# A change to a kernel

A Trainium2 kernel in raw Bass. Each change is traced through the code before it is run; then its result is given, and at the end why.

## The kernel

This version passes the check below. Parts that the changes do not touch are left out, as marked.

~~~python
import concourse.bass as bass
from concourse import mybir
from concourse.alu_op_type import AluOpType as ALU
from contextlib import ExitStack
def bass_preln_gnn(
    nc: bass.Bass,
    x: bass.AP,
    src: bass.AP,
    dst: bass.AP,
    edge_attr: bass.AP,
    msg_w1: bass.AP,
    msg_b1: bass.AP,
    msg_w2: bass.AP,
    msg_b2: bass.AP,
    upd_w1: bass.AP,
    upd_b1: bass.AP,
    upd_w2: bass.AP,
    upd_b2: bass.AP,
    out: bass.AP,
):
    f32 = mybir.dt.float32
    bf16 = mybir.dt.bfloat16
    i32 = mybir.dt.int32
    ACT = mybir.ActivationFunctionType
    AX = mybir.AxisListType
    NODES, D = x.shape
    EDGES, DE = edge_attr.shape
    EPS = 1e-5
    P = 128
    T = 16
    GN = P * T
    C = 4
    GE = P * C
    Q = T // 4
    G = -(-NODES // GN)
    LAST = G - 1
    R = 4
    QV = 2
    TV = 9
    assert 2 * DE == P and C == 4 and T == 16 and 8 < TV < 12
    assert G == -(-EDGES // GE) and LAST % R == 0
    NODE_LAST = NODES - GN
    EDGE_LAST = EDGES - GE
    CARRY_LAST = EDGE_LAST - 1 - (LAST - 1) * GE
    FAR = 1 << 20
    SQD = float(D) ** 0.5
    NT = T + 2 * C
    LN = 11
    NE = 6
    SB = 10
    SW = EDGES // SB
    FLAT = 4 * SW + (4 + SB) * GE + 2
    assert SW * SB == EDGES
    ctx = ExitStack()
    with ctx:
        def sb(name, shape, dt=f32):
            return ctx.enter_context(nc.sbuf_tensor(name, shape, dt))
        def ps(name):
            return ctx.enter_context(nc.psum_tensor(name, [P, 512], f32))
        def sem(name):
            return ctx.enter_context(nc.semaphore(name))
        mask_dram = nc.dram_tensor("mask_dram", [G, GE], bf16, kind="Internal").ap()
        src_sorted = nc.dram_tensor("src_sorted", [EDGES, 1], i32, kind="Internal").ap()
        dst_sorted = nc.dram_tensor("dst_sorted", [EDGES, 1], i32, kind="Internal").ap()
        erow_dram = nc.dram_tensor("erow_dram", [G * GE, D], f32, kind="Internal").ap()
        attr_sorted = nc.dram_tensor("attr_sorted", [EDGES, DE], f32, kind="Internal").ap()
# ... lines 67 to 71 left out
        c2_hi, c2_mid, c2_lo = (sb(n, [3, D], bf16) for n in ("c2_hi", "c2_mid", "c2_lo"))
        c2_rest, c2_rest2, c2_sum, c2_sum2 = (sb(n, [3, D]) for n in ("c2_rest", "c2_rest2", "c2_sum", "c2_sum2"))
        c2_parts = sb("c2_parts", [3, 4, D], bf16)
        ones3 = sb("ones3", [3, P], bf16)
        c2_rows = sb("c2_rows", [P, D])
        ident = sb("ident", [P, P])
        ones = sb("ones", [P, 1])
        pad = sb("pad", [1, 2])
        xin = [sb(f"xin{s}", [P, T, D]) for s in range(R)]
        y = [sb(f"y{s}", [P, T, D]) for s in range(2)]
        hT = [sb(f"hT{s}", [D, 512]) for s in range(2)]
        uT = [sb(f"uT{q}", [D, 4, P]) for q in range(Q)]
        xs = [sb(f"xs{s}", [P, C, D]) for s in range(2)]
        xd = [sb(f"xd{s}", [P, C, D]) for s in range(R)]
        ys = [sb(f"ys{s}", [P, C, D]) for s in range(2)]
        yd = [sb(f"yd{s}", [P, C, D]) for s in range(2)]
        ea = [sb(f"ea{s}", [P, C, DE]) for s in range(2)]
        mask = [sb(f"mask{s}", [P, GE], bf16) for s in range(2)]
        run = [sb(f"run{s}", [D, GE]) for s in range(2)]
        hsT, hdT, eaT = sb("hsT", [D, GE]), sb("hdT", [D, GE]), sb("eaT", [DE, GE])
        zT, mT, preT, ueT = sb("zT", [D, GE]), sb("mT", [D, GE]), sb("preT", [D, GE]), sb("ueT", [D, C, P])
# ... lines 93 to 100 left out
        DEXT = FLAT - GE - 2
# ... lines 102 to 107 left out
        far_flag = sb("far_flag", [G, 1])
        sf, df, wf = hsT[0:G, :], hdT[0:G, :], zT[0:G, :]
        same_next, bad = mT[0:G, :], preT[0:G, :]
        bad_sum = sb("bad_sum", [G, 2])
        mrow = sb("mrow", [G, GE], bf16)
        in_idx, out_idx = sb("in_idx", [P, G, 2, C], i32), sb("out_idx", [P, G, C], i32)
        g_idx = [sb(f"g_idx{s}", [P, 2, C], i32) for s in range(R)]
        o_idx = [sb(f"o_idx{s}", [P, C], i32) for s in range(R)]
        rank_col, src_col, dst_col = (o_idx[0][0:G, n:n + 1] for n in range(3))
        flags = sb("flags", [1, 2], i32)
        bT = [ps("bT0"), ps("bT1")]
        bP = [ps("bP0"), ps("bP1")]
        bO = [ps("bO0"), ps("bO1")]
        bM, bE = ps("bM"), ps("bE")
        s_x = [sem(f"s_x{s}") for s in range(R)]
        s_ea = [sem(f"s_ea{s}") for s in range(2)]
        s_src = [sem(f"s_src{s}") for s in range(2)]
        s_store = [sem(f"s_store{s}") for s in range(R)]
        s_erow = [sem(f"s_erow{s}") for s in range(R)]
        s_scat, s_back = sem("s_scat"), sem("s_back")
        s_w, s_dext, s_srow, s_mstore = sem("s_w"), sem("s_dext"), sem("s_srow"), sem("s_mstore")
        s_fill, s_ident, s_iota = sem("s_fill"), sem("s_ident"), sem("s_iota")
        s_idc, s_bad = sem("s_idc"), sem("s_bad")
        s_sorted_keys = sem("s_sorted_keys")
        s_flag_ps, s_flag = sem("s_flag_ps"), sem("s_flag")
        s_mrow, s_idf, s_idx_ps, s_idx = sem("s_mrow"), sem("s_idf"), sem("s_idx_ps"), sem("s_idx")
        s_w2t_ps, s_w2t, s_v_ps, s_v = sem("s_w2t_ps"), sem("s_w2t"), sem("s_v_ps"), sem("s_v")
        s_ln = sem("s_ln")
        s_root = sem("s_root")
        s_tiles_stats = sem("s_tiles_stats")
        s_y = sem("s_y")
        s_ye = sem("s_ye")
        s_y2, s_y3 = sem("s_y2"), sem("s_y3")
        s_rows = sem("s_rows")
        v_c2 = sem("v_c2")
        s_c2 = sem("s_c2")
        p_hT, p_ea, p_hs, p_hd = sem("p_hT"), sem("p_ea"), sem("p_hs"), sem("p_hd")
        p_pre, p_z, p_m, p_pree, p_out, p_oute = (sem(n) for n in ("p_pre", "p_z", "p_m", "p_pree", "p_out", "p_oute"))
        a_hT, a_ea, a_hs, a_hd, a_u, a_z, a_m, a_ue = (sem(n) for n in ("a_hT", "a_ea", "a_hs", "a_hd", "a_u", "a_z", "a_m", "a_ue"))
        v_run, v_pree, v_out, v_oute = sem("v_run"), sem("v_pree"), sem("v_out"), sem("v_oute")
        v_init = sem("v_init")
        r_blk, r_step, r_rank, r_row, r_scat, r_dma = (sem(n) for n in ("r_blk", "r_step", "r_rank", "r_row", "r_scat", "r_dma"))
        r_iota, r_col = sem("r_iota"), sem("r_col")
        s_gi, s_oi = sem("s_gi"), sem("s_oi")
        dst_blk = flat[0:G, 0:SW].bitcast(i32)
        pos_blk = flat[0:G, SW:2 * SW]
        cmp_a, cmp_b = flat[0:G, 2 * SW:3 * SW], flat[0:G, 3 * SW:4 * SW]
        base_f = 4 * SW
        own = flat[0:G, base_f:base_f + GE]
        own_b = flat[0:G, base_f + GE:base_f + 2 * GE]
# ... lines 158 to 160 left out
        def wait(eng, s, count):
            if not (isinstance(count, int) and count <= 0):
                eng.wait_ge(s, count)
        def filled(i, k, slots):
            return (R // slots) * i + k // slots + 1
        def node_rows(t, base):
            return t[bass.ds(base, GN), :].rearrange("(p t) d -> p t d", t=T)
        def attr_rows(t, base):
            return t[bass.ds(base, GE), :].rearrange("(p c) d -> p c d", c=C)
        def col(v):
            return v.rearrange("(n a) -> n a", a=1)
        W_LOADS = 11 * 16
        def plus_c2(eng, t):
            n = t.shape[1]
            return eng.tensor_tensor(out=t, in0=t, in1=c2_rows[:, :].rearrange("p (a d) -> p a d", a=1).to_broadcast([P, n, D]),
                                     op=ALU.add)
        block = ctx.enter_context(nc.Block())
        @block.sync
        def _(sp):
            def load_x(base, s):
                sp.dma_start(xin[s][:, :, :], node_rows(x, base)).then_inc(s_x[s], 16)
            def load_keys(d):
                mid = bass.AP(tensor=d.tensor, offset=d.offset + GE - 1, ap=[[GE, LAST - 1], [1, GE + 2]])
                sp.dma_start(dext[1:LAST, :], mid).then_inc(s_dext, 16)
                sp.dma_start(dext[0:1, 1:GE + 2], d[0:GE + 1].rearrange("(a n) -> a n", a=1)).then_inc(s_dext, 16)
                sp.dma_start(dext[LAST:G, 0:GE + 1], d[EDGE_LAST - 1:EDGES].rearrange("(a n) -> a n", a=1)).then_inc(s_dext, 16)
            def load_src(v):
                sp.dma_start(srow[0:LAST, :], v[0:LAST * GE].rearrange("(g n) -> g n", n=GE)).then_inc(s_srow, 16)
                sp.dma_start(srow[LAST:G, :], v[EDGE_LAST:EDGES].rearrange("(g n) -> g n", n=GE)).then_inc(s_srow, 16)
# ... lines 190 to 201 left out
                def attr_column(c):
                    rest = edge_attr[0:LAST * GE, :].rearrange("(g n) d -> g n d", n=GE)[:, c, :]
                    sp.dma_start(attr_row[0:LAST, :], rest).then_inc(r_row, 16)
                    sp.dma_start(attr_row[LAST:G, :], edge_attr[bass.ds(c + EDGE_LAST, 1), :]).then_inc(r_row, 16)
# ... lines 206 to 222 left out
            def load_edges(g, base, s):
                m = mask_dram[bass.ds(g, 1), :].rearrange("a n -> (a n)")
                sp.dma_start(mask[s][:, :], m.partition_broadcast(P)).then_inc(s_ea[s], 16)
                with sp.If(unsorted != 0):
                    sp.dma_start(ea[s][:, :, :], attr_rows(attr_sorted, base)).then_inc(s_ea[s], 16)
                with sp.If(unsorted == 0):
                    sp.dma_start(ea[s][:, :, :], attr_rows(edge_attr, base)).then_inc(s_ea[s], 16)
            load_edges(0, 0, 0)
            load_edges(1, GE, 1)
            def step(i, k):
                g = R * i + k
                static = isinstance(g, int)
                if not static or g + 3 <= LAST:
                    if not static or g > 0:
                        sp.wait_ge(s_store[(k - 1) % R], 16 * filled(i, k - 1, R))
                    load_x(NODE_LAST if static and g + 3 == LAST else (g + 3) * GN, (k + 3) % R)
                if not static or g + 2 <= LAST:
                    sp.wait_ge(p_ea, g + 1)
                    sp.wait_ge(v_run, g + 1)
                    load_edges(g + 2, EDGE_LAST if static and g + 2 == LAST else (g + 2) * GE, k % 2)
                sp.wait_ge(v_out, Q * (g + 1))
                sp.dma_start(node_rows(out, g * GN), xin[k % R][:, :, :]).then_inc(s_store[k % R], 16)
            def last_step():
                k = LAST % R
                last_before = (LAST - 1) % R
                sp.wait_ge(s_store[last_before], 16 * filled(0, LAST - 1, R))
                for q in range(Q):
                    sp.wait_ge(v_out, Q * LAST + q + 1)
                    sp.dma_start(node_rows(out, NODE_LAST)[:, 4 * q:4 * q + 4, :],
                                 xin[k][:, 4 * q:4 * q + 4, :]).then_inc(s_store[k], 16)
            for k in range(R):
                step(0, k)
            with sp.Fori(1, LAST // R - 1) as i:
                for k in range(R):
                    step(i, k)
            for k in range(R):
                step(LAST // R - 1, k)
            last_step()
            for k in range(R):
                sp.wait_ge(s_store[k], 16 * (LAST // R + Q * (k == 0)))
        @block.gpsimd
        def _(pool):
            def carry_wait(n=0):
                pool.tensor_tensor(out=pad[:, n:n + 1], in0=ident[0:1, 0:1], in1=ident[0:1, 0:1], op=ALU.add)
            pool.memset(dext[:, 0:1], -1).then_inc(s_fill, 1)
            pool.memset(dext[:, GE + 1:GE + 2], FAR).then_inc(s_fill, 1)
            pool.iota(gidx[:, :], pattern=[[0, 1]], base=0, channel_multiplier=1).then_inc(s_iota, 1)
            pool.memset(ident[:, :], 0.0).then_inc(s_ident, 1)
            pool.memset(ones[:, :], 1.0).then_inc(s_ident, 1)
            pool.wait_ge(s_ident, 2)
            pool.affine_select(out=ident[:, :], in_=ident[:, :], compare_op=ALU.not_equal, fill=1.0,
# ... lines 274 to 277 left out
            with pool.If(unsorted != 0):
                pool.iota(pos_blk, pattern=[[1, SW]], base=0, channel_multiplier=0,
                          allow_small_or_imprecise_dtypes=True).then_inc(r_iota, 1)
                pool.iota(own, pattern=[[1, GE]], base=0, channel_multiplier=0,
                          allow_small_or_imprecise_dtypes=True).then_inc(r_iota, 1)
                pool.wait_ge(r_rank, 1)
                pool.wait_ge(s_srow, 32)
                with pool.Fori(0, GE) as c:
                    pool.wait_ge(r_row, (c + 1) * 32)
                    pool.tensor_copy(rank_col, rank[:, bass.ds(c, 1)]).then_inc(r_col, 1)
                    pool.tensor_copy(src_col, srow[:, bass.ds(c, 1)]).then_inc(r_col, 1)
                    pool.tensor_copy(dst_col, dext[:, bass.ds(c + 1, 1)]).then_inc(r_col, 1)
                    pool.wait_ge(r_col, 3 * (c + 1))
                    carry_wait()
                    off = bass.IndirectOffsetOnAxis(rank_col, 0)
                    pool.indirect_dma_start(attr_sorted, off, attr_row, None).then_inc(r_scat, 16)
                    pool.indirect_dma_start(src_sorted, off, src_col, None).then_inc(r_scat, 16)
                    pool.indirect_dma_start(dst_sorted, off, dst_col, None).then_inc(r_scat, 16)
                    pool.wait_ge(r_scat, (c + 1) * 48)
                    carry_wait(1)
            def indices(g, r):
                pool.tensor_copy(g_idx[r][:, :, :], in_idx[:, bass.ds(g, 1), :, :].rearrange("p a n c -> p (a n) c")).then_inc(s_gi, 1)
            def gather(n, t, s, r):
                for c in range(C):
                    pool.indirect_dma_start(t[:, c, :], None, x,
                                            bass.IndirectOffsetOnAxis(g_idx[r][:, n, c:c + 1], 0)).then_inc(s_src[s], 16)
            def row_indices(g, s):
                pool.tensor_copy(o_idx[s][:, :], out_idx[:, g, :]).then_inc(s_oi, 1)
                pool.wait_ge(s_oi, g + 1)
                carry_wait()
            def scatter(s, done):
                for c in range(C):
                    pool.indirect_dma_start(out, bass.IndirectOffsetOnAxis(o_idx[s][:, c:c + 1], 0),
                                            xd[s][:, c, :], None,
                                            bounds_check=NODES - 1, oob_is_err=False).then_inc(done, 16)
            pool.wait_ge(s_idx, 2)
            indices(0, 0)
            indices(1, 1)
            pool.wait_ge(s_gi, 2)
            for k in range(2):
                gather(0, xs[k], k, k)
                gather(1, xd[k], k, k)
            pool.wait_ge(s_idx, 3)
            pool.wait_ge(s_w, W_LOADS)
            pool.wait_ge(s_flag, 2)
            late = pool.value_load(flags[0:1, 1:2])
            def step(i, k):
                g = R * i + k
                static = isinstance(g, int)
                if not static or g + 2 <= LAST:
                    indices(g + 2, (k + 2) % R)
                    pool.wait_ge(s_ye, 2 * g + 1)
                    pool.wait_ge(s_gi, g + 3)
                    carry_wait()
                    gather(0, xs[k % 2], k % 2, (k + 2) % R)
                    if not static or g >= 2:
                        pool.wait_ge(s_erow[(k - 2) % R], C * 16 * filled(i, k - 2, R))
                pool.wait_ge(s_ye, 2 * (g + 1))
                plus_c2(pool, xd[k % R][:, :, :]).then_inc(s_rows, 1)
                if not static or g + 2 <= LAST:
                    gather(1, xd[(k + 2) % R], k % 2, (k + 2) % R)
                if not static or g > 0:
                    p = (k - 1) % R
                    pool.wait_ge(v_oute, g)
                    pool.wait_ge(s_store[p], 16 * filled(i, k - 1, R))
                    row_indices(g - 1, p)
                    with pool.If(late == 0):
                        scatter(p, s_erow[p])
                    with pool.If(late != 0):
                        for c in range(C):
                            pool.dma_start(erow_dram[bass.ds((g - 1) * GE + c * P, P), :],
                                           xd[p][:, c, :]).then_inc(s_erow[p], 16)
            for k in range(R):
                step(0, k)
            with pool.Fori(1, LAST // R - 1) as i:
                for k in range(R):
                    step(i, k)
            for k in range(R):
                step(LAST // R - 1, k)
            step(LAST // R, 0)
            pool.wait_ge(v_oute, G)
            row_indices(LAST, 0)
            pool.wait_ge(s_store[0], 16 * (LAST // R + Q))
            for k in range(R):
                pool.wait_ge(s_erow[k], C * 16 * (LAST // R))
            scatter(0, s_scat)
            pool.wait_ge(s_scat, 16 * C)
            with pool.If(late != 0):
                with pool.Fori(0, LAST) as g:
                    pool.tensor_copy(o_idx[0][:, :], out_idx[:, g, :]).then_inc(s_oi, 1)
                    for c in range(C):
                        pool.dma_start(xd[0][:, c, :], erow_dram[bass.ds(g * GE + c * P, P), :]).then_inc(s_back, 16)
                    pool.wait_ge(s_back, 16 * C * (g + 1))
                    pool.wait_ge(s_oi, G + g + 1)
                    carry_wait()
                    scatter(0, s_scat)
                    pool.wait_ge(s_scat, 16 * C * (g + 2))
                    carry_wait(1)
        @block.scalar
        def _(act):
            def relu_scaled(o, i):
                return nc.scalar.activation(o, i, ACT.Relu, scale=SQD)
            def norm_tiles(s, r, js):
                for j in js:
                    last = nc.scalar.activation(y[s][:, j, :], xin[r][:, j, :], ACT.Identity,
                                                scale=rstd[s][:, j:j + 1], bias=shift[s][:, j:j + 1])
                    if j == 3 * T // 4 - 1:
                        last.then_inc(s_y2, 1)
                    if j == T - 1:
                        last.then_inc(s_y3, 1)
            def norm_edges(s, r, js):
                for j in js:
                    t, tile, k = (xs[s], ys, j) if j < C else (xd[r], yd, j - C)
                    last = nc.scalar.activation(tile[s][:, k, :], t[:, k, :], ACT.Identity,
                                                scale=rstd[s][:, T + j:T + j + 1], bias=shift[s][:, T + j:T + j + 1])
                    if k == C - 1:
                        last.then_inc(s_ye, 1)
            act.wait_ge(s_dext, 48)
            for t, v in ((W2, msg_w2), (U1b, upd_w1[D:2 * D, :]), (b2, col(msg_b2)), (b1, col(msg_b1)), (c1, col(upd_b1)),
                         (W1a, msg_w1[0:D, :]), (W1b, msg_w1[D:D + DE, :]), (U1a, upd_w1[0:D, :]), (U2, upd_w2),
                         (c2, upd_b2.partition_broadcast(3)), (c2_rows, upd_b2.partition_broadcast(P))):
                act.dma_start(t[:, :], v).then_inc(s_w, 16)
            def root(chain, j=slice(0, NT)):
                act.wait_ge(s_ln, LN * chain + 6)
                nc.scalar.activation(st_root[:, j], st_v[:, j], ACT.Sqrt).then_inc(s_root, 1)
# ... lines 403 to 405 left out
            act.wait_ge(s_v_ps, 1)
            nc.scalar.activation(V[:, :], bE[:, 0:D], ACT.Copy).then_inc(s_v, 1)
            nc.scalar.activation(vb[:, :], bE[:, D:D + 1], ACT.Copy).then_inc(s_v, 1)
            act.wait_ge(s_v, 2)
            act.wait_ge(s_w, W_LOADS)
            act.wait_ge(p_hT, 1)
            relu_scaled(hT[0][:, :], bT[0][:, :]).then_inc(a_hT, 1)
# ... lines 413 to 417 left out
            def evac_u(g, k):
                act.wait_ge(p_pre, Q * g + k + 1)
                nc.scalar.activation(uT[k][:, :, :].rearrange("d c p -> d (c p)"), bP[0][:, :], ACT.Relu,
                                     bias=c1[:, 0:1]).then_inc(a_u, 1)
# ... lines 422 to 474 left out
        @block.vector
        def _(dve):
            nc.vector.memset(run[1][:, :], 0.0).then_inc(v_init, 1)
            nc.vector.memset(ones3[:, :], 1.0).then_inc(v_init, 1)
            def stats(r, js):
                for j in js:
                    t, k = (xin[r], j) if j < T else (xs[r % 2], j - T) if j < T + C else (xd[r], j - T - C)
                    last = nc.vector.bn_stats(st[:, j, :], t[:, k, :])
                return last
            dve.wait_ge(s_dext, 48)
            dve.wait_ge(s_fill, 2)
            nc.vector.tensor_tensor(out=bad[:, :], in0=d_cur, in1=d_next, op=ALU.is_gt).then_inc(s_idc, 1)
            dve.wait_ge(s_idc, 1)
            nc.vector.reduce_sum(bad_sum[:, 0:1], bad[:, :], axis=AX.X).then_inc(s_bad, 1)
            dve.wait_ge(s_flag_ps, 1)
            nc.vector.tensor_copy(flags[0:1, 0:1], bE[0:1, 0:1]).then_inc(s_flag, 1)
            dve.wait_ge(s_flag, 1)
            unsorted = dve.value_load(flags[0:1, 0:1])
            with dve.If(unsorted != 0):
                dve.wait_ge(r_iota, 2)
                dve.wait_ge(s_iota, 1)
                nc.vector.tensor_copy(df[:, :], d_cur).then_inc(r_dma, 1)
                nc.vector.tensor_scalar(bound[:, :], gidx[:, :], float(GE), float(EDGE_LAST), ALU.mult, ALU.min).then_inc(r_dma, 1)
                dve.wait_ge(r_dma, 2)
                nc.vector.tensor_scalar(own, own, bound[:, 0:1], None, ALU.add).then_inc(r_dma, 1)
                dve.wait_ge(r_dma, 3)
                for b in range(SB):
# ... lines 502 to 504 left out
                    def count_column(c):
                        n = c * 4 + b * 4 * GE
                        wait(dve, r_step, n)
                        nc.vector.tensor_scalar(cmp_a, dst_blk, df[:, bass.ds(c, 1)], 32768.0, ALU.subtract, ALU.mult).then_inc(r_step, 1)
                        dve.wait_ge(r_step, n + 1)
                        nc.vector.scalar_tensor_tensor(out=cmp_b, in0=cmp_a, scalar=own_b[:, bass.ds(c, 1)], in1=pos_blk,
                                                       op0=ALU.subtract, op1=ALU.add).then_inc(r_step, 1)
                        dve.wait_ge(r_step, n + 2)
                        nc.vector.tensor_scalar(cmp_a, cmp_b, 0.0, None, ALU.is_lt).then_inc(r_step, 1)
                        dve.wait_ge(r_step, n + 3)
                        nc.vector.reduce_sum(part[:, b, bass.ds(c, 1)], cmp_a, axis=AX.X).then_inc(r_step, 1)
# ... lines 516 to 524 left out
            V_ = nc.vector
# ... lines 526 to 529 left out
            def index_table(n, t, bank):
                dve.wait_ge(s_idx_ps, n + 1)
                V_.tensor_copy(t.rearrange("p g c -> p c g"),
                               bank[:, 0:C * G].rearrange("p (c g) -> p c g", c=C)).then_inc(s_idx, 1)
            index_table(0, in_idx[:, :, 0, :], bT[0])
            index_table(1, in_idx[:, :, 1, :], bT[1])
            V_.tensor_scalar(bound[:, :], gidx[:, :], float(GN), float(GN), ALU.mult, ALU.add).then_inc(s_idc, 1)
            V_.tensor_scalar(lastg[:, :], gidx[:, :], float(LAST), float(FAR), ALU.is_equal, ALU.mult).then_inc(s_idc, 1)
            dve.wait_ge(s_idc, 4)
            V_.tensor_scalar(bound[:, :], bound[:, :], float(NODE_LAST), lastg[:, 0:1], ALU.min, ALU.add).then_inc(s_idc, 1)
            dve.wait_ge(s_idf, 2)
            V_.scalar_tensor_tensor(out=wf[:, :], in0=same_next[:, :], scalar=float(FAR), in1=df[:, :],
                                    op0=ALU.mult, op1=ALU.add).then_inc(s_idf, 1)
            dve.wait_ge(s_idc, 5)
            V_.tensor_scalar(bad[:, :], df[:, :], bound[:, 0:1], None, ALU.is_ge).then_inc(s_idc, 1)
            dve.wait_ge(s_idc, 6)
            V_.reduce_sum(bad_sum[:, 1:2], bad[:, :], axis=AX.X).then_inc(s_bad, 1)
            index_table(2, out_idx[:, :, :], bP[0])
            dve.wait_ge(s_flag_ps, 2)
            V_.tensor_copy(flags[0:1, 1:2], bO[1][0:1, 0:1]).then_inc(s_flag, 1)
            def ln_variance(chain, s, j=slice(0, NT)):
                n = LN * chain
                dve.wait_ge(s_tiles_stats, 1 if j.stop == T else 2 * chain)
                V_.tensor_tensor(out=st_dif[:, j], in0=st[:, j, 1], in1=st[:, j, 4], op=ALU.subtract).then_inc(s_ln, 1)
                V_.scalar_tensor_tensor(out=st_q[:, j], in0=st[:, j, 2], scalar=float(D) * EPS, in1=st[:, j, 5],
                                        op0=ALU.add, op1=ALU.add).then_inc(s_ln, 1)
                V_.tensor_tensor(out=st_sum[:, j], in0=st[:, j, 1], in1=st[:, j, 4], op=ALU.add).then_inc(s_ln, 1)
                dve.wait_ge(s_ln, n + 1)
                V_.tensor_tensor(out=st_dd[:, j], in0=st_dif[:, j], in1=st_dif[:, j], op=ALU.mult).then_inc(s_ln, 1)
                dve.wait_ge(s_ln, n + 3)
                V_.tensor_scalar(mean[s][:, j], st_sum[:, j], 0.5, None, ALU.mult).then_inc(s_ln, 1)
                dve.wait_ge(s_ln, n + 4)
                V_.scalar_tensor_tensor(out=st_v[:, j], in0=st_dd[:, j], scalar=float(D) / 4, in1=st_q[:, j],
                                        op0=ALU.mult, op1=ALU.add).then_inc(s_ln, 1)
            def ln_inverse(chain, j=slice(0, NT)):
                dve.wait_ge(s_root, chain + 1)
                V_.reciprocal(st_r[:, j], st_root[:, j]).then_inc(s_ln, 1)
            def ln_newton1(chain, j=slice(0, NT)):
                dve.wait_ge(s_ln, LN * chain + 7)
                V_.scalar_tensor_tensor(out=st_dd[:, j], in0=st_r[:, j], scalar=-0.5, in1=st_r[:, j],
                                        op0=ALU.mult, op1=ALU.mult).then_inc(s_ln, 1)
            def ln_newton2(chain, j=slice(0, NT)):
                dve.wait_ge(s_ln, LN * chain + 8)
                V_.tensor_tensor(out=st_q[:, j], in0=st_dd[:, j], in1=st_v[:, j], op=ALU.mult).then_inc(s_ln, 1)
            def ln_rstd(chain, s, j=slice(0, NT)):
                dve.wait_ge(s_ln, LN * chain + 9)
                V_.scalar_tensor_tensor(out=rstd[s][:, j], in0=st_q[:, j], scalar=1.5, in1=st_r[:, j],
                                        op0=ALU.add, op1=ALU.mult).then_inc(s_ln, 1)
            def ln_shift(chain, s, j=slice(0, NT)):
                dve.wait_ge(s_ln, LN * chain + 10)
                V_.scalar_tensor_tensor(out=shift[s][:, j], in0=mean[s][:, j], scalar=-1.0, in1=rstd[s][:, j],
                                        op0=ALU.mult, op1=ALU.mult).then_inc(s_ln, 1)
            def with_c2(g, r):
                dve.wait_ge(s_y, (Q - 1) * g + QV)
                dve.wait_ge(s_w, W_LOADS)
                plus_c2(nc.vector, xin[r][:, 0:4 * QV, :]).then_inc(v_c2, 1)
            def norm_tile(s, r, k):
                return V_.tensor_scalar(y[s][:, k, :], xin[r][:, k, :], mean[s][:, k:k + 1], rstd[s][:, k:k + 1],
                                        ALU.subtract, ALU.mult)
            def norm(g, r, q, start=None):
                s = r % 2
                start = 4 * q if start is None else start
                for k in range(start, min(4 * q + 4, TV)):
                    last = norm_tile(s, r, k)
                last.then_inc(s_y, 1)
# ... lines 595 to 637 left out
            def add_out(g, r, q):
                dve.wait_ge(p_out, Q * g + q + 1)
                if q == 0:
                    dve.wait_ge(v_c2, g + 1)
                if q >= 2:
                    dve.wait_ge((s_y2, s_y3)[q - 2], g + 1)
                o = xin[r][:, 4 * q:4 * q + 4, :].rearrange("p t d -> p (t d)")
                V_.tensor_tensor(out=o, in0=bO[q % 2][:, :], in1=o, op=ALU.add).then_inc(v_out, 1)
            def group(i, k):
                g, s = R * i + k, k % 2
                more = not isinstance(g, int) or g < LAST
                if more:
                    nxt = (k + 1) % R
                    dve.wait_ge(s_x[nxt], 16 * filled(i, k + 1, R))
                    dve.wait_ge(s_ln, LN * (g + 2))
                    stats(nxt, range(T)).then_inc(s_tiles_stats, 1)
                    dve.wait_ge(s_src[1 - s], 2 * C * 16 * filled(i, k + 1, 2))
                    stats(nxt, range(T, NT)).then_inc(s_tiles_stats, 1)
                    wait(dve, s_ye, 2 * g)
                    wait(dve, s_y, (Q - 1) * g)
                    wait(dve, s_y3, g)
                add_out(g, k % R, 0)
                if more:
                    ln_variance(g + 2, 1 - s)
                dve.wait_ge(a_m, g + 1)
                wait(dve, v_run, g)
                dve.wait_ge(s_ea[s], 32 * filled(i, k, 2))
                last_col = CARRY_LAST if isinstance(g, int) and g == LAST else GE - 1
                V_.tensor_tensor_scan(run[s][:, :], mask[s][:, :], mT[:, :], run[1 - s][:, last_col:last_col + 1],
                                      ALU.mult, ALU.add).then_inc(v_run, 1)
                if more:
                    ln_inverse(g + 2)
# ... lines 670 to 688 left out
                    norm(g + 1, (k + 1) % R, 2)
                    with_c2(g + 1, (k + 1) % R)
                add_out(g, k % R, 2)
                if not more:
                    add_out(g, k % R, 3)
                dve.wait_ge(p_oute, g + 1)
                dve.wait_ge(s_rows, g + 1)
                o = xd[k % R][:, :, :]
                V_.tensor_tensor(out=o, in0=bE[:, :].rearrange("p (c d) -> p c d", c=C), in1=o, op=ALU.add).then_inc(v_oute, 1)
                if more:
                    add_out(g, k % R, 3)
            dve.wait_ge(v_init, 1)
            for k in range(R):
# ... lines 702 to 707 left out
        def _(pe):
            mm = nc.tensor.matmul
            pe.wait_ge(s_ident, 3)
            pe.wait_ge(s_bad, 1)
            mm(bE[0:1, 0:1], bad_sum[:, 0:1], ones[0:G, 0:1], start=True, stop=True).then_inc(s_flag_ps, 1)
            for n, (t, bank) in enumerate(((sf, bT[0]), (df, bT[1]), (wf, bP[0]))):
                pe.wait_ge(s_idf, n + 1)
                for c in range(C):
                    last = nc.tensor.transpose(bank[:, c * G:(c + 1) * G],
                                               t[:, :].rearrange("g (p c) -> g c p", c=C)[:, c, :], ident[0:G, 0:G])
                last.then_inc(s_idx_ps, 1)
            pe.wait_ge(s_bad, 2)
            mm(bO[1][0:1, 0:1], bad_sum[:, 1:2], ones[0:G, 0:1], start=True, stop=True).then_inc(s_flag_ps, 1)
            pe.wait_ge(s_w, W_LOADS)
            nc.tensor.transpose(bM[:, 0:D], W2[:, :], ident[:, :]).then_inc(s_w2t_ps, 1)
            pe.wait_ge(s_w2t, 1)
            pe.wait_ge(s_flag, 1)
            mm(bE[:, 0:D], W2T[:, :], U1b[:, :], start=True, stop=True)
            mm(bE[:, D:D + 1], U1b[:, :], b2[:, 0:1], start=True, stop=True).then_inc(s_v_ps, 1)
            def transposed(bank, tiles):
                for k, t in enumerate(tiles):
                    last = nc.tensor.transpose(bank[:, k * P:(k + 1) * P], t, ident[:, :])
                return last
            def quarter(s, q):
                return [y[s][:, k, :] for k in range(4 * q, 4 * q + 4)]
            def update(g, k, h):
                pe.wait_ge(a_hT, Q * g + k + 1)
                mm(bP[0][:, :], U1a[:, :], h[:, :], start=True, stop=True).then_inc(p_pre, 1)
            def bias(bank, g):
                if isinstance(g, int) and g == 0:
                    pe.wait_ge(s_c2, 8)
                    pe.wait_ge(v_init, 2)
                mm(bank[:, :], ones3[:, :], c2_parts[:, :, :].rearrange("n a d -> n (a d)"), start=True, stop=False)
            def output(bank, u, biased):
                for c in range(4):
                    last = mm(bank[:, c * D:(c + 1) * D], u[:, c, :], U2[:, :], start=not biased, stop=not biased or c == 3)
                return last
            pe.wait_ge(s_idx, 3)
            pe.wait_ge(s_y, 1)
            transposed(bT[0], quarter(0, 0)).then_inc(p_hT, 1)
            pe.wait_ge(s_v, 2)
            pe.wait_ge(s_flag, 2)
            def group(i, k):
                g, s = R * i + k, k % 2
                more = not isinstance(g, int) or g < LAST
                pe.wait_ge(s_y, (Q - 1) * g + 2)
                wait(pe, a_hT, Q * g)
                pe.wait_ge(s_ea[s], 32 * filled(i, k, 2))
                wait(pe, a_m, g)
                transposed(bT[1], quarter(s, 1)).then_inc(p_hT, 1)
                transposed(bM, [ea[s][:, c:c + 2, :].rearrange("p c d -> p (c d)") for c in range(0, C, 2)]).then_inc(p_ea, 1)
                wait(pe, a_u, Q * g)
                update(g, 0, hT[0])
                pe.wait_ge(s_ye, 2 * g + 1)
                pe.wait_ge(a_hT, Q * g + 1)
                transposed(bT[0], [ys[s][:, c, :] for c in range(C)]).then_inc(p_hs, 1)
                pe.wait_ge(s_y, (Q - 1) * g + 3)
                pe.wait_ge(s_y2, g + 1)
# ... lines 766 to 778 left out
                pe.wait_ge(a_z, g + 1)
                mm(bM[:, :], V[:, :], zT[:, :], start=True, stop=True).then_inc(p_m, 1)
                pe.wait_ge(a_hd, g + 1)
                mm(bP[1][:, :], U1a[:, :], hdT[:, :], start=True, stop=True).then_inc(p_pree, 1)
                pe.wait_ge(a_u, Q * g + 2)
                update(g, 2, hT[0])
                pe.wait_ge(s_y3, g + 1)
                transposed(bT[1], quarter(s, 3)).then_inc(p_hT, 1)
                output(bO[1], uT[1], False).then_inc(p_out, 1)
                pe.wait_ge(v_out, Q * g + 1)
                bias(bO[0], g)
                pe.wait_ge(a_u, Q * g + 3)
                update(g, 3, hT[1])
                output(bO[0], uT[2], True).then_inc(p_out, 1)
                if more:
                    pe.wait_ge(s_y, (Q - 1) * g + 4)
                    transposed(bT[0], quarter(1 - s, 0)).then_inc(p_hT, 1)
                def update_edges():
                    wait(pe, v_oute, g)
                    pe.wait_ge(a_ue, g + 1)
                    output(bE, ueT, False).then_inc(p_oute, 1)
                if more:
                    update_edges()
                pe.wait_ge(v_out, Q * g + 2)
                bias(bO[1], g)
                pe.wait_ge(a_u, Q * g + 4)
                output(bO[1], uT[3], True).then_inc(p_out, 1)
                if not more:
                    update_edges()
# ... lines 808 to 813 left out
_INS = ['x', 'src', 'dst', 'edge_attr_64', 'L0_gnn_msg_w1', 'L0_gnn_msg_b1', 'L0_gnn_msg_w2', 'L0_gnn_msg_b2',
        'L0_gnn_upd_w1', 'L0_gnn_upd_b1', 'L0_gnn_upd_w2', 'L0_gnn_upd_b2']
def kernel(**inputs):
# ... lines 817 to 822 left out
    for name in _INS:
        a = _np.ascontiguousarray(inputs[name])
        arrays[f"in_{name}_dram"] = a
        args.append(nc.dram_tensor(f"in_{name}_dram", a.shape, _mybir.dt.from_np(a.dtype), kind="ExternalInput").ap())
    x = arrays["in_x_dram"]
    args.append(nc.dram_tensor("out_dram", x.shape, _mybir.dt.from_np(x.dtype), kind="ExternalOutput").ap())
# ... lines 829 to 832 left out
~~~

## The check

Each version is built for the chip and then run in the instruction-level simulator with its race detector on. The run must end, and the outputs must be finite and agree with the reference within bounds. A version can fail by a data race, a semaphore race, a deadlock, NaN or inf, wrong values, a read of memory that it has not written, or a refusal by the build. The simulator fills memory that was never written with NaN and refuses most reads of bytes that still belong to an earlier tile.

## Change 1, to the kernel above

~~~diff
--- before.py
+++ after.py
@@ -37,6 +37,7 @@
     R = 4
     QV = 2
     TV = 9
+    AHEAD = 2
     assert 2 * DE == P and C == 4 and T == 16 and 8 < TV < 12
     assert G == -(-EDGES // GE) and LAST % R == 0
     NODE_LAST = NODES - GN
@@ -75,13 +76,13 @@
         ones3 = sb("ones3", [3, P], bf16)
         c2_rows = sb("c2_rows", [P, D])
         ident = sb("ident", [P, P])
-        ones = sb("ones", [P, 1])
+        ones = sb("ones", [P, P])
         pad = sb("pad", [1, 2])
         xin = [sb(f"xin{s}", [P, T, D]) for s in range(R)]
         y = [sb(f"y{s}", [P, T, D]) for s in range(2)]
         hT = [sb(f"hT{s}", [D, 512]) for s in range(2)]
         uT = [sb(f"uT{q}", [D, 4, P]) for q in range(Q)]
-        xs = [sb(f"xs{s}", [P, C, D]) for s in range(2)]
+        xs = [sb(f"xs{s}", [P, C, D]) for s in range(R)]
         xd = [sb(f"xd{s}", [P, C, D]) for s in range(R)]
         ys = [sb(f"ys{s}", [P, C, D]) for s in range(2)]
         yd = [sb(f"yd{s}", [P, C, D]) for s in range(2)]
@@ -111,9 +112,10 @@
         bad_sum = sb("bad_sum", [G, 2])
         mrow = sb("mrow", [G, GE], bf16)
         in_idx, out_idx = sb("in_idx", [P, G, 2, C], i32), sb("out_idx", [P, G, C], i32)
-        g_idx = [sb(f"g_idx{s}", [P, 2, C], i32) for s in range(R)]
-        o_idx = [sb(f"o_idx{s}", [P, C], i32) for s in range(R)]
-        rank_col, src_col, dst_col = (o_idx[0][0:G, n:n + 1] for n in range(3))
+        row_idx = sb("row_idx", [P, G, C], i32)
+        o_idx = sb("o_idx", [P, C], i32)
+        rank_col, src_col, dst_col = (o_idx[0:G, n:n + 1] for n in range(3))
+        skip = sb("skip", [P, 1])
         flags = sb("flags", [1, 2], i32)
         bT = [ps("bT0"), ps("bT1")]
         bP = [ps("bP0"), ps("bP1")]
@@ -121,10 +123,11 @@
         bM, bE = ps("bM"), ps("bE")
         s_x = [sem(f"s_x{s}") for s in range(R)]
         s_ea = [sem(f"s_ea{s}") for s in range(2)]
-        s_src = [sem(f"s_src{s}") for s in range(2)]
+        s_src = [sem(f"s_src{s}") for s in range(R)]
         s_store = [sem(f"s_store{s}") for s in range(R)]
-        s_erow = [sem(f"s_erow{s}") for s in range(R)]
-        s_scat, s_back = sem("s_scat"), sem("s_back")
+        s_keep = [sem(f"s_keep{s}") for s in range(R)]
+        s_scat = [sem(f"s_scat{s}") for s in range(R)]
+        s_late, s_back = sem("s_late"), sem("s_back")
         s_w, s_dext, s_srow, s_mstore = sem("s_w"), sem("s_dext"), sem("s_srow"), sem("s_mstore")
         s_fill, s_ident, s_iota = sem("s_fill"), sem("s_ident"), sem("s_iota")
         s_idc, s_bad = sem("s_idc"), sem("s_bad")
@@ -138,7 +141,6 @@
         s_y = sem("s_y")
         s_ye = sem("s_ye")
         s_y2, s_y3 = sem("s_y2"), sem("s_y3")
-        s_rows = sem("s_rows")
         v_c2 = sem("v_c2")
         s_c2 = sem("s_c2")
         p_hT, p_ea, p_hs, p_hd = sem("p_hT"), sem("p_ea"), sem("p_hs"), sem("p_hd")
@@ -148,7 +150,7 @@
         v_init = sem("v_init")
         r_blk, r_step, r_rank, r_row, r_scat, r_dma = (sem(n) for n in ("r_blk", "r_step", "r_rank", "r_row", "r_scat", "r_dma"))
         r_iota, r_col = sem("r_iota"), sem("r_col")
-        s_gi, s_oi = sem("s_gi"), sem("s_oi")
+        s_skip, s_oi = sem("s_skip"), sem("s_oi")
         dst_blk = flat[0:G, 0:SW].bitcast(i32)
         pos_blk = flat[0:G, SW:2 * SW]
         cmp_a, cmp_b = flat[0:G, 2 * SW:3 * SW], flat[0:G, 3 * SW:4 * SW]
@@ -229,9 +231,15 @@
                     sp.dma_start(ea[s][:, :, :], attr_rows(edge_attr, base)).then_inc(s_ea[s], 16)
             load_edges(0, 0, 0)
             load_edges(1, GE, 1)
+            def keep_rows(g, s):
+                sp.wait_ge(v_oute, g + 1)
+                sp.dma_start(erow_dram[bass.ds(g * GE, GE), :].rearrange("(p c) d -> p c d", c=C),
+                             xd[s][:, :, :]).then_inc(s_keep[s], 16)
             def step(i, k):
                 g = R * i + k
                 static = isinstance(g, int)
+                if not static or g > 0:
+                    keep_rows(g - 1, (k - 1) % R)
                 if not static or g + 3 <= LAST:
                     if not static or g > 0:
                         sp.wait_ge(s_store[(k - 1) % R], 16 * filled(i, k - 1, R))
@@ -245,6 +253,7 @@
             def last_step():
                 k = LAST % R
                 last_before = (LAST - 1) % R
+                keep_rows(LAST - 1, last_before)
                 sp.wait_ge(s_store[last_before], 16 * filled(0, LAST - 1, R))
                 for q in range(Q):
                     sp.wait_ge(v_out, Q * LAST + q + 1)
@@ -258,6 +267,7 @@
             for k in range(R):
                 step(LAST // R - 1, k)
             last_step()
+            keep_rows(LAST, LAST % R)
             for k in range(R):
                 sp.wait_ge(s_store[k], 16 * (LAST // R + Q * (k == 0)))
         @block.gpsimd
@@ -295,83 +305,55 @@
                     pool.indirect_dma_start(dst_sorted, off, dst_col, None).then_inc(r_scat, 16)
                     pool.wait_ge(r_scat, (c + 1) * 48)
                     carry_wait(1)
-            def indices(g, r):
-                pool.tensor_copy(g_idx[r][:, :, :], in_idx[:, bass.ds(g, 1), :, :].rearrange("p a n c -> p (a n) c")).then_inc(s_gi, 1)
-            def gather(n, t, s, r):
+            def gather(n, t, g):
                 for c in range(C):
                     pool.indirect_dma_start(t[:, c, :], None, x,
-                                            bass.IndirectOffsetOnAxis(g_idx[r][:, n, c:c + 1], 0)).then_inc(s_src[s], 16)
-            def row_indices(g, s):
-                pool.tensor_copy(o_idx[s][:, :], out_idx[:, g, :]).then_inc(s_oi, 1)
-                pool.wait_ge(s_oi, g + 1)
-                carry_wait()
-            def scatter(s, done):
+                                            bass.IndirectOffsetOnAxis(in_idx[:, g, n, c:c + 1], 0)).then_inc(s_src[g % R], 16)
+            def scatter(g):
                 for c in range(C):
-                    pool.indirect_dma_start(out, bass.IndirectOffsetOnAxis(o_idx[s][:, c:c + 1], 0),
-                                            xd[s][:, c, :], None,
-                                            bounds_check=NODES - 1, oob_is_err=False).then_inc(done, 16)
+                    pool.indirect_dma_start(out, bass.IndirectOffsetOnAxis(row_idx[:, g, c:c + 1], 0), xd[g % R][:, c, :], None,
+                                            bounds_check=NODES - 1, oob_is_err=False).then_inc(s_scat[g % R], 16)
             pool.wait_ge(s_idx, 2)
-            indices(0, 0)
-            indices(1, 1)
-            pool.wait_ge(s_gi, 2)
-            for k in range(2):
-                gather(0, xs[k], k, k)
-                gather(1, xd[k], k, k)
-            pool.wait_ge(s_idx, 3)
-            pool.wait_ge(s_w, W_LOADS)
+            for g in range(AHEAD):
+                gather(0, xs[g % R], g)
+                gather(1, xd[g % R], g)
+            pool.wait_ge(s_idx, 4)
+            for g in range(G):
+                n, old = g + AHEAD, g + AHEAD - R
+                if n < G:
+                    if old >= 0:
+                        pool.wait_ge(s_ye, 2 * old + 1)
+                    gather(0, xs[n % R], n)
+                    if old >= 0:
+                        pool.wait_ge(s_scat[n % R], 16 * C * (old // R + 1))
+                        pool.wait_ge(s_keep[n % R], 16 * (old // R + 1))
+                    gather(1, xd[n % R], n)
+                if g > 0:
+                    pool.wait_ge(v_oute, g)
+                    pool.wait_ge(s_store[(g - 1) % R], 16 * ((g - 1) // R + 1))
+                    scatter(g - 1)
+            pool.wait_ge(v_oute, G)
+            pool.wait_ge(s_store[LAST % R], 16 * (LAST // R + Q))
+            for k in range(R):
+                pool.wait_ge(s_scat[k], 16 * C * (LAST // R))
+            scatter(LAST)
+            for k in range(R):
+                pool.wait_ge(s_scat[k], 16 * C * (LAST // R + (k == 0)))
             pool.wait_ge(s_flag, 2)
             late = pool.value_load(flags[0:1, 1:2])
-            def step(i, k):
-                g = R * i + k
-                static = isinstance(g, int)
-                if not static or g + 2 <= LAST:
-                    indices(g + 2, (k + 2) % R)
-                    pool.wait_ge(s_ye, 2 * g + 1)
-                    pool.wait_ge(s_gi, g + 3)
+            with pool.If(late != 0):
+                for k in range(R):
+                    pool.wait_ge(s_keep[k], 16 * (LAST // R + (k == 0)))
+                with pool.Fori(0, G) as g:
+                    pool.tensor_copy(o_idx[:, :], out_idx[:, g, :]).then_inc(s_oi, 1)
+                    pool.dma_start(xd[0][:, :, :], erow_dram[bass.ds(g * GE, GE), :].rearrange("(p c) d -> p c d", c=C)).then_inc(s_back, 16)
+                    pool.wait_ge(s_back, 16 * (g + 1))
+                    pool.wait_ge(s_oi, g + 1)
                     carry_wait()
-                    gather(0, xs[k % 2], k % 2, (k + 2) % R)
-                    if not static or g >= 2:
-                        pool.wait_ge(s_erow[(k - 2) % R], C * 16 * filled(i, k - 2, R))
-                pool.wait_ge(s_ye, 2 * (g + 1))
-                plus_c2(pool, xd[k % R][:, :, :]).then_inc(s_rows, 1)
-                if not static or g + 2 <= LAST:
-                    gather(1, xd[(k + 2) % R], k % 2, (k + 2) % R)
-                if not static or g > 0:
-                    p = (k - 1) % R
-                    pool.wait_ge(v_oute, g)
-                    pool.wait_ge(s_store[p], 16 * filled(i, k - 1, R))
-                    row_indices(g - 1, p)
-                    with pool.If(late == 0):
-                        scatter(p, s_erow[p])
-                    with pool.If(late != 0):
-                        for c in range(C):
-                            pool.dma_start(erow_dram[bass.ds((g - 1) * GE + c * P, P), :],
-                                           xd[p][:, c, :]).then_inc(s_erow[p], 16)
-            for k in range(R):
-                step(0, k)
-            with pool.Fori(1, LAST // R - 1) as i:
-                for k in range(R):
-                    step(i, k)
-            for k in range(R):
-                step(LAST // R - 1, k)
-            step(LAST // R, 0)
-            pool.wait_ge(v_oute, G)
-            row_indices(LAST, 0)
-            pool.wait_ge(s_store[0], 16 * (LAST // R + Q))
-            for k in range(R):
-                pool.wait_ge(s_erow[k], C * 16 * (LAST // R))
-            scatter(0, s_scat)
-            pool.wait_ge(s_scat, 16 * C)
-            with pool.If(late != 0):
-                with pool.Fori(0, LAST) as g:
-                    pool.tensor_copy(o_idx[0][:, :], out_idx[:, g, :]).then_inc(s_oi, 1)
                     for c in range(C):
-                        pool.dma_start(xd[0][:, c, :], erow_dram[bass.ds(g * GE + c * P, P), :]).then_inc(s_back, 16)
-                    pool.wait_ge(s_back, 16 * C * (g + 1))
-                    pool.wait_ge(s_oi, G + g + 1)
-                    carry_wait()
-                    scatter(0, s_scat)
-                    pool.wait_ge(s_scat, 16 * C * (g + 2))
+                        pool.indirect_dma_start(out, bass.IndirectOffsetOnAxis(o_idx[:, c:c + 1], 0), xd[0][:, c, :], None,
+                                                bounds_check=NODES - 1, oob_is_err=False).then_inc(s_late, 16)
+                    pool.wait_ge(s_late, 16 * C * (g + 1))
                     carry_wait(1)
         @block.scalar
         def _(act):
@@ -387,7 +369,7 @@
                         last.then_inc(s_y3, 1)
             def norm_edges(s, r, js):
                 for j in js:
-                    t, tile, k = (xs[s], ys, j) if j < C else (xd[r], yd, j - C)
+                    t, tile, k = (xs[r], ys, j) if j < C else (xd[r], yd, j - C)
                     last = nc.scalar.activation(tile[s][:, k, :], t[:, k, :], ACT.Identity,
                                                 scale=rstd[s][:, T + j:T + j + 1], bias=shift[s][:, T + j:T + j + 1])
                     if k == C - 1:
@@ -478,7 +460,7 @@
             nc.vector.memset(ones3[:, :], 1.0).then_inc(v_init, 1)
             def stats(r, js):
                 for j in js:
-                    t, k = (xin[r], j) if j < T else (xs[r % 2], j - T) if j < T + C else (xd[r], j - T - C)
+                    t, k = (xin[r], j) if j < T else (xs[r], j - T) if j < T + C else (xd[r], j - T - C)
                     last = nc.vector.bn_stats(st[:, j, :], t[:, k, :])
                 return last
             dve.wait_ge(s_dext, 48)
@@ -547,6 +529,10 @@
             index_table(2, out_idx[:, :, :], bP[0])
             dve.wait_ge(s_flag_ps, 2)
             V_.tensor_copy(flags[0:1, 1:2], bO[1][0:1, 0:1]).then_inc(s_flag, 1)
+            V_.tensor_scalar(skip[:, :], bO[1][:, 0:1], 1.0, float(FAR), ALU.min, ALU.mult).then_inc(s_skip, 1)
+            dve.wait_ge(s_skip, 1)
+            V_.tensor_scalar(row_idx[:, :, :].rearrange("p g c -> p c g"),
+                             bP[0][:, 0:C * G].rearrange("p (c g) -> p c g", c=C), skip[:, 0:1], None, ALU.add).then_inc(s_idx, 1)
             def ln_variance(chain, s, j=slice(0, NT)):
                 n = LN * chain
                 dve.wait_ge(s_tiles_stats, 1 if j.stop == T else 2 * chain)
@@ -651,7 +637,7 @@
                     dve.wait_ge(s_x[nxt], 16 * filled(i, k + 1, R))
                     dve.wait_ge(s_ln, LN * (g + 2))
                     stats(nxt, range(T)).then_inc(s_tiles_stats, 1)
-                    dve.wait_ge(s_src[1 - s], 2 * C * 16 * filled(i, k + 1, 2))
+                    dve.wait_ge(s_src[nxt], 2 * C * 16 * filled(i, k + 1, R))
                     stats(nxt, range(T, NT)).then_inc(s_tiles_stats, 1)
                     wait(dve, s_ye, 2 * g)
                     wait(dve, s_y, (Q - 1) * g)
@@ -692,7 +678,6 @@
                 if not more:
                     add_out(g, k % R, 3)
                 dve.wait_ge(p_oute, g + 1)
-                dve.wait_ge(s_rows, g + 1)
                 o = xd[k % R][:, :, :]
                 V_.tensor_tensor(out=o, in0=bE[:, :].rearrange("p (c d) -> p c d", c=C), in1=o, op=ALU.add).then_inc(v_oute, 1)
                 if more:
@@ -717,7 +702,7 @@
                                                t[:, :].rearrange("g (p c) -> g c p", c=C)[:, c, :], ident[0:G, 0:G])
                 last.then_inc(s_idx_ps, 1)
             pe.wait_ge(s_bad, 2)
-            mm(bO[1][0:1, 0:1], bad_sum[:, 1:2], ones[0:G, 0:1], start=True, stop=True).then_inc(s_flag_ps, 1)
+            mm(bO[1][:, 0:1], ones[0:G, :], bad_sum[:, 1:2], start=True, stop=True).then_inc(s_flag_ps, 1)
             pe.wait_ge(s_w, W_LOADS)
             nc.tensor.transpose(bM[:, 0:D], W2[:, :], ident[:, :]).then_inc(s_w2t_ps, 1)
             pe.wait_ge(s_w2t, 1)
@@ -742,7 +727,7 @@
                 for c in range(4):
                     last = mm(bank[:, c * D:(c + 1) * D], u[:, c, :], U2[:, :], start=not biased, stop=not biased or c == 3)
                 return last
-            pe.wait_ge(s_idx, 3)
+            pe.wait_ge(s_idx, 4)
             pe.wait_ge(s_y, 1)
             transposed(bT[0], quarter(0, 0)).then_inc(p_hT, 1)
             pe.wait_ge(s_v, 2)
@@ -795,8 +780,9 @@
                     transposed(bT[0], quarter(1 - s, 0)).then_inc(p_hT, 1)
                 def update_edges():
                     wait(pe, v_oute, g)
+                    bias(bE, g)
                     pe.wait_ge(a_ue, g + 1)
-                    output(bE, ueT, False).then_inc(p_oute, 1)
+                    output(bE, ueT, True).then_inc(p_oute, 1)
                 if more:
                     update_edges()
                 pe.wait_ge(v_out, Q * g + 2)
~~~

### Trace

1. Diff in order.
 - `AHEAD = 2`; `ones` becomes [P, P]; `xs` goes from 2 to R=4 slots.
 - `g_idx` is dropped, `o_idx` becomes one buffer, and `row_idx` [P,G,C] and `skip` [P,1] are new.
 - `s_src` has 4 entries, `s_keep` and `s_scat` have 4 each, `s_late` and `s_skip` are added; `s_erow`, `s_rows` and `s_gi` go.
 - SP: `keep_rows` stores `xd` to `erow_dram` for every group.
 - Pool: the loop is unrolled statically, gathers index from `in_idx`, scatters index from `row_idx`, `plus_c2` on `xd` is removed, and the late replay covers all G groups.
 - ACT and DVE index `xs[r]`; DVE writes `skip` and `row_idx` (a fourth `s_idx`), waits `s_src[nxt]`, and loses the `s_rows` wait.
 - PE: the flag matmul writes [128,1] of `bO[1]`, waits `s_idx` 4, and adds `bias(bE, g)`.

2. Shapes. `bE` is [P,512] and is viewed as C=4 blocks of D, so D=128; GE=512, GN=2048. Space grows by 508 bytes (`ones`), 4096 (`xs`), 16·G (`row_idx`) and 4, less 128 and 48. The total cannot be formed, because lines 67 to 71 and 93 to 107 are partly left out and EDGES is not printed.

3. Flag matmul: `mm(bO[1][:, 0:1], ones[0:G, :], bad_sum[:, 1:2])`. K=G, M=128, N=1, so every partition gets the sum of the late counts. `ones` was fully set and PE waited `s_ident` 3. `bad_sum[:, 1:2]` is covered by `s_bad` 2. The result is the same number that `flags[0:1, 1:2]` took before.

4. `skip` = min(count,1)·FAR: 0 when nothing is late, 2^20 otherwise. DVE reads `bO[1]` after `s_flag_ps` 2. `row_idx` waits `s_skip` 1, then reads one PSUM tensor, `bP[0]`, plus an SBUF fp32 [P,1] scalar, which is legal. The largest value is 2·2^20 plus a node index; in fp32 it is exact below 2^24. Out-of-bound rows are dropped by `bounds_check`.

5. Can PE overwrite `bP[0]` or `bO[1]` while these two DVE reads run? The reads end before the fourth `s_idx`. PE's intervening writes go to `bM` and `bE`; `update` and `output` follow `pe.wait_ge(s_idx, 4)`. That wait closes both banks. It cannot deadlock: DVE needs only `s_flag_ps` 2, which PE issues earlier in its stream.

6. Index producers. The gathers for g=0,1 read `in_idx` after `s_idx` 2, meaning tables 0 and 1 are complete. The scatters read `row_idx` after `s_idx` 4. Both are read in place, so no copy has to be waited for, and the vanished `s_gi` and `s_oi` waits guarded only those copies. Is a missing `carry_wait` before a gather harmful? Each wait sits before the Pool DMA that needs it. These waits use constants, and the semaphore increments come from the producers themselves. The old first gathers after `s_gi` 2 and the old final scatter had that form too.

7. Pool slots by hand. g=0: n=2, old=-2, gathers into untouched `xs[2]`, `xd[2]`. g=1: n=3, then v_oute 1, store 0, scatter(0). g=2: n=4, old=0: `s_ye` ≥ 1, gather `xs[0]`; `s_scat[0]` ≥ 64, `s_keep[0]` ≥ 16, gather `xd[0]`. g=6: n=8, old=4: `s_ye` ≥ 9, `s_scat[0]` ≥ 128, `s_keep[0]` ≥ 32. At g=LAST no gather; scatter(LAST-1). `s_ye` 2·old+1 is the end of ACT's reads of that `xs`; the DVE statistics precede it through `rstd`. Whether an alias lies over `xd[2]` or `xd[3]` in the left-out declarations is not visible.

8. `s_src` counts. One fill is 8 DMAs of 16, or 128. DVE at g=3 (i=0,k=3) waits `s_src[0]` ≥ 128·filled(0,4,4)=128·2, the fill of group 4. At g=0 it waits `s_src[1]` ≥ 128. Could two fills mix in one count? Fill n+4 starts after `s_ye` of group n, which follows the wait for all of fill n, so no.

9. Deadlock. DVE group g needs gather g+1, issued in Pool iteration g-1. That iteration needs scatter(g-3), store g-3 and keep(g-3). Keep(g-3) is at the head of SP step g-2 and needs v_oute g-2, from DVE group g-3. All lie behind DVE. SP has just waited v_out Q·(g-2), which DVE produces after that v_oute, so `keep_rows` adds no backward edge.

10. `keep_rows` memory. It reads `xd[s]` while the scatter reads the same slot: two reads. The next writer is gather(1), gated by both `s_keep` and `s_scat`. Ranges g·GE to g·GE+511 in `erow_dram` are disjoint, and the replay uses the same `(p c)` layout. The final keeps are waited on only in the late branch; otherwise nobody reads them, and their source is not rewritten.

11. Removal of `s_rows`. It covered Pool's write to `xd` and, through `s_ye`, ACT's read. The Pool write is gone. DVE's add waits `p_oute` g+1; PE gave it after `a_ue` g+1 and `a_hd` g+1, and ACT runs FIFO past the `yd` normalisation. The read is ordered before the write.

12. Bias into `bE`. `wait(pe, v_oute, g)` orders DVE's last read. For g=0, `s_v` 2 covers ACT's reads and `s_flag` 1 the flag copy. `bias` with start=True writes 512 columns, as c2_parts gives 4·128; four `start=False` matmuls then add. The Trainium skill's PSUM page says the first matmul of a group clears the bank's bits and later ones accumulate where bits are set. No other group opens in `bE` between. `bias` now precedes the `a_ue` wait; might another use of `bE` be hit? Lines 766 to 778 are left out, but the printed waits on `a_z` and `a_hd` precede this point. The value is bias plus update plus x, the old sum with c2 in three bf16 parts, as `bO` already uses.

13. Order in `out`. scatter(g-1) follows store g-1, and earlier iterations waited earlier stores. Rows at or past the bound are counted late, so active rows lie in stored territory. scatter(LAST) waits `s_store[0]` 16·(LAST/4+4) and `s_scat[k]` 64·(LAST/4) for all k, which protects duplicate rows of the overlapping last group. Before replay every scatter completes, then `s_keep` counts match: LAST/4, plus one for slot 0. Replay waits `s_back`, `s_oi` and `s_late` each trip.

14. Weighing. No printed line leaves an access unordered, a count short or a value altered. The riskiest new access is the refill of `xd[n % R]` while SP and Pool read the old group; the paired `s_scat` and `s_keep` waits close it. What remains is the unseen space total, hidden aliases and the unwaited last keep stores. The forecast is a pass.

Verdict before the run: it passes the check (chance of passing: 82 in 100).

### Result

The version failed with a semaphore race.

~~~text
SemaphoreRace: The program ends on core 0 but no engine of the core is ordered after these semaphore increments. Wait for each on core 0 before the program ends (a plain Pool drain also waits for Pool's own DMAs):
  semaphore $114 s_keep0: SP (I-517) (incremented it to 208)
~~~

## Trying a fix

Step 10 found the unwaited last keeps but judged them harmless. With `s_keep0` at 208 = 16·13, LAST is 48; outside the late branch Pool waits only to 192. Slots 1 to 3 likewise end at 192 against 176 waited. SP needs unconditional final waits beside those for `s_store`.

~~~diff
--- before.py
+++ after.py
@@ -271,4 +271,5 @@
             for k in range(R):
                 sp.wait_ge(s_store[k], 16 * (LAST // R + Q * (k == 0)))
+                sp.wait_ge(s_keep[k], 16 * (LAST // R + (k == 0)))
         @block.gpsimd
         def _(pool):
~~~

SP has issued all 49 keeps before its final loop, so the waits for 208 on slot 0 and 192 on the others count every keep and cannot block. Pool still holds its own waits for the replay. No space is added. The remaining risk is a second fault hidden behind the end-of-program report, such as wrong values or an alias in left-out lines. A pass is likely. Chance of passing: 90 in 100.

The patched version passed the check.

The pass confirms that the four added waits clear the reported fault; the patched version was not run on a chip. They are real completion waits, so the patch cures it and keeps every part of the change. It gives up only ending before stores that nothing reads when `late` is 0. The message names `s_keep0` alone, so it does not show that the added waits on slots 1 to 3 were needed, and no run tested them alone. Moving Pool's four waits ahead of its `If` is another place for the repair.

## Why change 1 failed

The deciding rule comes from the message: on the path taken, some engine of the core must be ordered after each DMA's semaphore increment before the program ends. For `s_keep[0]` the wait for the full count stands inside `pool.If(late != 0)`, so this run took the path on which `late` is 0.

Slots 1 to 3 are one fill short outside the `If` too, yet the message does not name them. The likely reason is order. SP issued their last keeps before the final stores of `out`, whose semaphore it waits for, and the Trainium skill's DMA page says that a semaphore increment lands only after the earlier writes of its DMA engine. `keep_rows(LAST, LAST % R)` is issued after all of those stores, so no awaited DMA follows it.

Before the change, Pool waited `s_erow[k]` for every slot and then `s_scat`, both outside any `If`, whichever branch had issued the stores. With `late` 0 nobody reads `erow_dram`, so `out` is not touched. Whether a DMA outliving the program harms a chip run is not settled.

The trace in hindsight. Step 10 met the fault and dismissed it: "The final keeps are waited on only in the late branch; otherwise nobody reads them, and their source is not rewritten." It judged only the data and assumed that a semaphore increment needs no waiter, although the check names semaphore races as a failure class of their own. Step 14 repeated "the unwaited last keep stores" as residue and still forecast a pass. Its claim that no printed line leaves "a count short" was false for `s_keep[0]` on the path with `late` 0.

SP's closing loop, as the change left it, waited `s_store` alone; a glance from each new semaphore to its last unconditional wait would have been enough. Step 7 ran trips 0, 1, 2 and 6 and said "At g=LAST no gather". It never computed the last refill's `s_keep` count, which stops one fill short on every slot. Step 6 rested partly on what the earlier kernel did, which was no proof, though no run shows a fault there.

To carry over. When a change adds DMAs with their own semaphores, compare each semaphore's final count with the largest wait that runs on every path to the end; a wait inside a runtime `If` does not count for the other path. Where that wait falls short, look for another awaited event that is ordered after the last increment; if there is none, and it is not one of Pool's own DMAs behind which a plain Pool drain follows, the program ends with the increment unordered.
